# A change to a kernel

A Trainium2 kernel in raw Bass. Each change is traced through the code before it is run; then its result is given, and at the end why.

## The inputs

From the reference program:

~~~python
kernel_name = 'mk_conv_preact_d2_conv_nchw256_r4_2b1e96'
~~~

The reference program's inputs, by name, type and shape:

~~~text
x: float32 [32, 64, 56, 56]
L0_conv_dw_weight: float32 [64, 1, 3, 3]
L0_conv_prelu1_a: float32 [64]
L0_conv_bn1_gamma: float32 [64]
L0_conv_bn1_beta: float32 [64]
L0_conv_bn1_mean: float32 [64]
L0_conv_bn1_var: float32 [64]
L0_conv_pw_weight: float32 [64, 64]
L0_conv_prelu2_a: float32 [64]
L0_conv_bn2_gamma: float32 [64]
L0_conv_bn2_beta: float32 [64]
L0_conv_bn2_mean: float32 [64]
L0_conv_bn2_var: float32 [64]
L1_conv_W: float32 [576, 64]
L1_conv_b: float32 [576]
~~~

## The kernel

This version passes the check below.

~~~python
from contextlib import ExitStack
import concourse.bass as bass
from concourse import mybir
F32 = mybir.dt.float32
BF16 = mybir.dt.bfloat16
FP16 = mybir.dt.float16
U32 = mybir.dt.uint32
ALU = mybir.AluOpType
ACT = mybir.ActivationFunctionType
AX = mybir.AxisListType
P = 128
RING = 4
EPS = 1e-5
def preact_involution_kernel(nc, x, dw, a1, gam1, bet1, mu1, var1, pw, a2, gam2, bet2, mu2, var2, W, b, out):
    B, C, H, WD = x.shape
    KK = 9
    NPIX = H * WD
    TILES = B * C // P
    ROWS = 7
    CH = ROWS * WD
    CHUNKS = H // ROWS
    QUARTERS = CHUNKS // 2
    QP = 2 * CH
    QR = 2 * ROWS
    HP, WP = H + 2, WD + 2
    UNITS = QUARTERS * KK
    SLOTS = 3
    ADDS = 4
    N_GROUP = 2 * NPIX
    assert P == 2 * C and TILES % RING == 0 and UNITS % SLOTS == 0 and CH <= 512
    x_t = x.rearrange("(n s) c h w -> n (s c) (h w)", s=2)
    out_t = out.rearrange("(n s) c h w -> n (s c) (h w)", s=2)
    with ExitStack() as ctx:
        def sb(name, shape, dt):
            return ctx.enter_context(nc.sbuf_tensor(name, shape, dt))
        def sem(name):
            return ctx.enter_context(nc.semaphore(name))
        xb = sb("xb", [P, RING, NPIX], F32)
        signs = sb("signs", [P, HP, WP], BF16)
        q = sb("q", [P, 2, HP, WP], F32)
        mirror = sb("mirror", [P, 2, QUARTERS, ROWS, WP], F32)
        unused = sb("unused", [P, NPIX], BF16)
        ab = sb("ab", [P, 2, 2, CH], BF16)
        relu = sb("relu", [P, 2, CH], F32)
        prod = sb("prod", [P, 2, KK, QP], F32)
        ob = sb("ob", [P, 2, QP], F32)
        st = sb("st", [P, RING, 23], F32)
        ident = sb("ident", [P, P], FP16)
        ident_bf = sb("ident_bf", [P, P], BF16)
        pw_k = sb("pw_k", [P, P], BF16)
        dw_diag = sb("dw_diag", [P, KK, P], BF16)
        pw_block = sb("pw_block", [P, P], BF16)
        pw_a = sb("pw_a", [P, P], BF16)
        pw_b = sb("pw_b", [P, P], BF16)
        ident_f32 = sb("ident_f32", [P, P], F32)
        w_t = sb("w_t", [P, KK, C], F32)
        bias = sb("bias", [P, KK], F32)
        col = sb("col", [P, 35], F32)
        minus_half = sb("minus_half", [P, 2], F32)
        minus_k_terms = sb("minus_k_terms", [P, 1], BF16)
        dws = sb("dws", [P, KK], F32)
        RAW = KK * C + C + 2 * KK + 10
        raw = prod[:, 0, 0, 0:RAW]
        LARGE = KK * C + KK
        w_raw, b_raw = raw[:, 0:KK * C], raw[:, KK * C:LARGE]
        pw_raw, dw_raw = raw[:, LARGE:LARGE + C], raw[:, LARGE + C:LARGE + C + KK]
        prm = raw[:, RAW - 10:RAW]
        tap_ps = ctx.enter_context(nc.psum_tensor("tap_ps", [P, SLOTS, 2, 512], F32))
        dw_ps = ctx.enter_context(nc.psum_tensor("dw_ps", [P, 512], F32))
        pw_ps = ctx.enter_context(nc.psum_tensor("pw_ps", [P, 512], F32))
        A1, GAM1, BET1, MU1, VAR1, A2, GAM2, BET2, MU2, VAR2 = range(10)
        (RS1, RS2,
         S1, SA, T1, S2, T2,
         SG, NTAU, A_SC, B_SC, A_BI, B_BI,
         HALF_T0, NEG_HALF_T0, KEEP_A, KEEP_B, STEP_A, STEP_B, W_A, W_B,
         C1, C2, NEG_K, Z_BI,
         TMP, VE1, VE2,
         SG2, C2_ABS, C1_SG, NEG_KC, Z_BI_SG,
         MEAN_SG, ROOT_SG) = range(35)
        SUM0, SH0, NM0, SQ0, SHV0, VAR0, RP0, R0, ZS, ZB = range(10)
        SUM1, SH1, NM1, SQ1, SHV1, VARIANCE1, RP1, QS, QB, B4, INV1, QS_SG, MEAN1 = range(10, 23)
        sums = sb("sums", [P, 2, 2, CHUNKS], F32)
        scaled = sb("scaled", [P, 2 * CHUNKS], F32)
        def c_(n):
            return col[:, n:n + 1]
        def two(n):
            return col[:, n:n + 2]
        def p_(n):
            return prm[:, n:n + 1]
        params_in, bn2_in, weights_in = sem("params_in"), sem("bn2_in"), sem("weights_in")
        w_in, w_both_in = sem("w_in"), sem("w_both_in")
        ident_ready, pads_ready, half_ready = sem("ident_ready"), sem("pads_ready"), sem("half_ready")
        pool_set, dve_set, act_set = sem("pool_set"), sem("dve_set"), sem("act_set")
        var_eps_ready, rs_ready, signs_ready = sem("var_eps_ready"), sem("rs_ready"), sem("signs_ready")
        bias_ready, w_turned, pw_turned, k_ready, pwk_ready = sem("bias_ready"), sem("w_turned"), sem("pw_turned"), sem("k_ready"), sem("pwk_ready")
        consts_ready, w_copied = sem("consts_ready"), sem("w_copied")
        x_loaded = [sem(f"x_loaded{i}") for i in range(RING)]
        sum0_done, nm0_done, sq0_done, var0_done, r0_done = sem("sum0_done"), sem("nm0_done"), sem("sq0_done"), sem("var0_done"), sem("r0_done")
        signs_done, z_done = sem("signs_done"), sem("z_done")
        sum1_done, nm1_done, sq1_done, var1_done, r1_done = sem("sum1_done"), sem("nm1_done"), sem("sq1_done"), sem("var1_done"), sem("r1_done")
        shuffled = [sem(f"shuffled_{name}") for name in ("mean0", "var0", "mean1", "var1")]
        pow0_done, pow1_done, r0_step, r1_step = sem("pow0_done"), sem("pow1_done"), sem("r0_step"), sem("r1_step")
        last_summed = sem("last_summed")
        q_done, inverse_done, b4_done = sem("q_done"), sem("inverse_done"), sem("b4_done")
        mirrored = [sem("mirrored0"), sem("mirrored1")]
        dw_ready, ab_done, pw_ready, relu_done, y_done, x1_done = (
            sem("dw_ready"), sem("ab_done"), sem("pw_ready"), sem("relu_done"), sem("y_done"), sem("x1_done"))
        taps_ready, prod_done, added = sem("taps_ready"), sem("prod_done"), sem("added")
        folded, mean_added = sem("folded"), sem("mean_added")
        stored = [sem("stored0"), sem("stored1")]
        def wait(eng, s, value):
            if value > 0:
                eng.wait_ge(s, value)
        class Tile:
            def __init__(self, n):
                self.n, self.slot, self.par = n, n % RING, n % 2
                self.first, self.last = n == 0, n == TILES - 1
            def count(self, per, plus=0):
                return self.n * per + plus
            def rounds(self, per=16):
                return (self.n // RING + 1) * per
        def program(step):
            for i in range(-3, TILES + 1):
                step(*(Tile(i + d) if 0 <= i + d < TILES else None for d in range(-1, 4)))
        def due(u, delay, first, every, count, now, later):
            for piece in range(count):
                at = first + every * piece + delay
                tile = now if at < UNITS else later
                if tile and at % UNITS == u:
                    yield tile, piece
        def chunks_due(u, delay, mid, front):
            return due(u, delay, FIRST_CHUNK, CHUNK_EVERY, CHUNKS, front, mid)
        def quarters_due(u, delay, done, taps):
            return due(u, delay, KK, KK, QUARTERS, taps, done)
        def rows3(ap):
            return ap.rearrange("p (a b) -> p a b", b=WD)
        block = ctx.enter_context(nc.Block())
        @block.sync
        def _(sp):
            for n, v in enumerate((a1, gam1, bet1, mu1, var1)):
                sp.dma_start(prm[0:C, n:n + 1], v.rearrange("(c a) -> c a", a=1)).then_inc(params_in, 16)
            sp.dma_start(pw_raw[0:C, :], pw).then_inc(params_in, 16)
            sp.dma_start(dw_raw[0:C, :], dw.rearrange("c a i j -> c (a i j)")).then_inc(params_in, 16)
            sp.dma_start(xb[:, 0, :], x_t[0]).then_inc(x_loaded[0], 16)
            sp.dma_start(w_raw[0:C, :].rearrange("c (k i) -> c k i", k=KK), W.rearrange("(c k) i -> c k i", k=KK)).then_inc(w_in, 16)
            sp.dma_start(b_raw[0:C, :], b.rearrange("(c k) -> c k", k=KK)).then_inc(w_in, 16)
            sp.wait_ge(params_in, 16 * 7)
            sp.wait_ge(bn2_in, 16 * 5)
            sp.dma_start(raw[C:P, LARGE:RAW], raw[0:C, LARGE:RAW]).then_inc(weights_in, 16)
            sp.wait_ge(w_in, 16 * 2)
            sp.dma_start(raw[C:P, 0:LARGE], raw[0:C, 0:LARGE]).then_inc(w_both_in, 16)
            def store(t, qq):
                if t.last and qq == QUARTERS - 1:
                    sp.wait_ge(last_summed, 4)
                else:
                    wait(sp, added, t.count(4 * ADDS, ADDS * (qq + 1)))
                sp.dma_start(out_t[t.n, :, qq * QP:(qq + 1) * QP],
                             ob[:, qq % 2, :]).then_inc(stored[qq % 2], 16)
            def mirror_half(t, half):
                wait(sp, q_done, t.count(2, half + 1))
                for side in range(2):
                    own, other = slice(side * C, side * C + C), slice(P - C - side * C, P - side * C)
                    for qq in range(half * 2, half * 2 + 2):
                        first = (2 * qq + side) * ROWS + 1
                        sp.dma_start(mirror[own, t.par, qq, :, :], q[other, t.par, first:first + ROWS, :]).then_inc(mirrored[half], 16)
            def step(done, taps, mid, front, load):
                if load and not load.first:
                    wait(sp, q_done, load.count(2, -6))
                    sp.dma_start(xb[:, load.slot, :],
                                 x_t[load.n]).then_inc(x_loaded[load.slot], 16)
                for u in range(UNITS):
                    for t, qq in quarters_due(u, OUT_DELAY + 1, done, taps):
                        store(t, qq)
                    for half in range(2):
                        if mid and u == Q_AT[half] + 1:
                            if half == 0:
                                wait(sp, taps_ready, mid.count(UNITS, -UNITS))
                            mirror_half(mid, half)
            program(step)
            for s in stored:
                sp.wait_ge(s, 16 * 2 * TILES)
        @block.gpsimd
        def _(pool):
            pool.memset(minus_half[:], -0.5).then_inc(pool_set, 1)
            pool.memset(ident[:], 0.0).then_inc(pool_set, 1)
            for n, v in enumerate((a2, gam2, bet2, mu2, var2)):
                pool.dma_start(prm[0:C, 5 + n:6 + n], v.rearrange("(c a) -> c a", a=1)).then_inc(bn2_in, 16)
            pool.memset(pw_block[:], 0.0).then_inc(half_ready, 1)
            pool.wait_ge(pool_set, 2)
            pool.affine_select(out=ident[:], in_=ident[:], compare_op=ALU.not_equal, fill=1.0, base=0,
                               pattern=[[-1, P]], channel_multiplier=1).then_inc(ident_ready, 1)
            pool.wait_ge(var_eps_ready, 1)
            pool.tensor_tensor(col[:, RS1:RS2 + 1], col[:, VE1:VE2 + 1], minus_half[:], ALU.pow).then_inc(rs_ready, 1)
            pool.wait_ge(consts_ready, 1)
            def s_(t, n):
                return st[:, t.slot, n:n + 1]
            def rstd(t, shuf, own, other, var, var_done, power, pow_done):
                wait(pool, shuf, t.count(1, 1))
                pool.tensor_scalar(s_(t, var), s_(t, own), s_(t, other), EPS * N_GROUP, ALU.add, ALU.add).then_inc(var_done, 1)
                wait(pool, var_done, t.count(1, 1))
                pool.tensor_tensor(s_(t, power), s_(t, var), minus_half[:, 0:1], ALU.pow).then_inc(pow_done, 1)
            def rstd0(t):
                rstd(t, shuffled[1], SQ0, SHV0, VAR0, var0_done, RP0, pow0_done)
            def rstd1(t):
                rstd(t, shuffled[3], SQ1, SHV1, VARIANCE1, var1_done, RP1, pow1_done)
            def add(dst, a, c):
                return pool.tensor_tensor(dst, a, c, ALU.add).then_inc(added, 1)
            def products(qq):
                return [prod[:, qq % 2, n, :] for n in range(KK)]
            def fold(t, qq):
                wait(pool, prod_done, t.count(UNITS, KK * qq + KK - 1))
                pool.dma_start(prod[:, qq % 2, 0:4, :], prod[:, qq % 2, 4:8, :], accum_op=ALU.add,
                               max_dma_last_dim=4 * QP).then_inc(folded, 16)
            def add23(t, qq):
                pr = products(qq)
                pool.wait_ge(folded, t.count(16 * 4, 16 * (qq + 1)))
                add(pr[2], pr[2], pr[3])
            def add01(t, qq):
                pr = products(qq)
                add(pr[0], pr[0], pr[1])
            def add02(t, qq):
                pr = products(qq)
                pool.wait_ge(added, t.count(4 * ADDS, ADDS * qq + 2))
                add(pr[0], pr[0], pr[2])
            def final(t, qq):
                pr = products(qq)
                wait(pool, mean_added, t.count(4, qq + 1))
                wait(pool, stored[qq % 2], t.count(16 * 2, 16 * (qq // 2)))
                wait(pool, added, t.count(4 * ADDS, ADDS * qq + 3))
                add(ob[:, qq % 2, :], pr[8], pr[0])
            def x1_relu(t, c):
                wait(pool, relu_done, t.count(CHUNKS, c + 1))
                wait(pool, y_done, t.count(CHUNKS, c + 1))
                xc = xb[:, t.slot, c * CH:(c + 1) * CH]
                pool.tensor_tensor(xc, xc, relu[:, c % 2, :], ALU.add).then_inc(x1_done, 1)
            def step(done, taps, mid, front, load):
                for u in range(UNITS):
                    for what, delay in ((fold, 0), (add23, ADD23_DELAY), (add01, ADD01_DELAY), (add02, ADD02_DELAY),
                                        (final, OUT_DELAY)):
                        for t, qq in quarters_due(u, delay, done, taps):
                            if not (t.last and qq == QUARTERS - 1):
                                what(t, qq)
                    for t, c in chunks_due(u, RELU_DELAY, mid, front):
                        x1_relu(t, c)
                    if front and u == R0_AT:
                        rstd0(front)
                    if mid and u == R1_AT:
                        rstd1(mid)
            program(step)
        @block.tensor
        def _(pe):
            pe.wait_ge(ident_ready, 1)
            pe.wait_ge(signs_ready, 2)
            pe.matmul(dw_ps[:, 0:P], pw_block[:], ident_bf[:], start=True, stop=True).then_inc(pw_turned, 1)
            pe.wait_ge(pwk_ready, 1)
            pe.matmul(pw_ps[:, 0:1], pw_k[:], minus_k_terms[:], start=True, stop=True).then_inc(k_ready, 1)
            pe.wait_ge(consts_ready, 1)
            def turn_w():
                pe.wait_ge(bias_ready, 1)
                for k in range(KK):
                    for side in range(2):
                        own = slice(side * C, side * C + C)
                        last = pe.matmul(tap_ps[own, 0, k // 8, (k % 8) * C:(k % 8) * C + C], w_raw[own, k * C:k * C + C],
                                         ident_f32[own, own], start=True, stop=True)
                last.then_inc(w_turned, 1)
            def unit(t, u):
                qq, k = divmod(u, KK)
                wait(pe, prod_done, t.count(UNITS, u + 1 - SLOTS))
                for half in range(2):
                    if u == half * UNITS // 2:
                        pe.wait_ge(mirrored[half], t.count(64, 64))
                for out_side in range(2):
                    for side in range(2):
                        own, to = slice(side * C, side * C + C), slice(out_side * C, out_side * C + C)
                        first = (2 * qq + side) * ROWS + 1
                        moving = q[own, t.par, first:first + ROWS, 1:1 + WD] if side == out_side else mirror[own, t.par, qq, :, 1:1 + WD]
                        mm = pe.matmul(rows3(tap_ps[to, u % SLOTS, side, 0:CH]), w_t[own, k, :], moving, start=True, stop=True)
                mm.then_inc(taps_ready, 1)
            def depthwise(t, c, taps):
                if c == 0 and taps.start == 0:
                    pe.wait_ge(signs_done, t.count(1, 1))
                if taps.start == 0:
                    wait(pe, ab_done, t.count(CHUNKS, c))
                for k in taps:
                    dy, dx = divmod(k, 3)
                    for side in range(2):
                        own = slice(side * C, side * C + C)
                        mm = pe.matmul(rows3(dw_ps[own, 0:CH]), dw_diag[own, k, own],
                                       signs[own, c * ROWS + dy:c * ROWS + dy + ROWS, dx:dx + WD],
                                       start=(k == 0), stop=(k == KK - 1))
                if taps.stop == KK:
                    mm.then_inc(dw_ready, 1)
            def pointwise(t, c):
                pe.wait_ge(ab_done, t.count(CHUNKS, c + 1))
                wait(pe, y_done, t.count(CHUNKS, c))
                for n, pw_n in enumerate((pw_a, pw_b)):
                    for side in range(2):
                        own = slice(side * C, side * C + C)
                        mm = pe.matmul(pw_ps[own, 0:CH], pw_n[own, own], ab[own, c % 2, n, :], start=(n == 0), stop=(n == 1))
                mm.then_inc(pw_ready, 1)
            def step(done, taps, mid, front, load):
                for u in range(UNITS):
                    if mid and mid.first and u == TURN_AT:
                        turn_w()
                    if taps and taps.first and u == 0:
                        pe.wait_ge(w_copied, 1)
                    if taps:
                        unit(taps, u)
                    for t, c in chunks_due(u, 0, mid, front):
                        depthwise(t, c, range(0, 5))
                    for t, c in chunks_due(u, 1, mid, front):
                        depthwise(t, c, range(5, KK))
                    for t, c in chunks_due(u, PW_DELAY, mid, front):
                        pointwise(t, c)
            program(step)
        @block.scalar
        def _(act):
            def acts(o, i, f, **kw):
                return nc.scalar.activation(o, i, f, **kw)
            act.wait_ge(weights_in, 16)
            act.wait_ge(half_ready, 1)
            acts(dws[:], dw_raw, ACT.Sign).then_inc(act_set, 1)
            acts(pw_block[0:C, 0:C], pw_raw[0:C, :], ACT.Sign)
            acts(pw_block[C:P, C:P], pw_raw[C:P, :], ACT.Sign).then_inc(signs_ready, 1)
            def s_(t, n):
                return st[:, t.slot, n:n + 1]
            def conv_act(t, c):
                act.wait_ge(dw_ready, t.count(CHUNKS, c + 1))
                wait(act, pw_ready, t.count(CHUNKS, c - 1))
                acts(ab[:, c % 2, 0, :], dw_ps[:, 0:CH], ACT.Sign, scale=c_(A_SC), bias=c_(A_BI))
                acts(ab[:, c % 2, 1, :], dw_ps[:, 0:CH], ACT.Sign, scale=c_(B_SC), bias=c_(B_BI)).then_inc(ab_done, 1)
            def relu_act(t, c):
                act.wait_ge(pw_ready, t.count(CHUNKS, c + 1))
                wait(act, x1_done, t.count(CHUNKS, c - 1))
                acts(relu[:, c % 2, :], pw_ps[:, 0:CH], ACT.Relu, scale=c_(C2_ABS), bias=c_(NEG_KC),
                     accum_out=sums[:, t.par, 1, c:c + 1]).then_inc(relu_done, 1)
            def sum0(t):
                act.wait_ge(x_loaded[t.slot], t.rounds())
                wait(act, sq1_done, t.count(1, -1))
                acts(unused[:], xb[:, t.slot, :], ACT.Copy, scale=-1.0 / N_GROUP, accum_out=s_(t, SUM0)).then_inc(sum0_done, 1)
            def square0(t):
                act.wait_ge(shuffled[0], t.count(1, 1))
                acts(s_(t, NM0), s_(t, SUM0), ACT.Identity, bias=s_(t, SH0)).then_inc(nm0_done, 1)
                act.wait_ge(nm0_done, t.count(1, 1))
                acts(unused[:], xb[:, t.slot, :], ACT.Square, bias=s_(t, NM0), accum_out=s_(t, SQ0)).then_inc(sq0_done, 1)
            def sum1(t):
                act.wait_ge(y_done, t.count(CHUNKS, CHUNKS))
                act.wait_ge(relu_done, t.count(CHUNKS, CHUNKS))
                wait(act, sum1_done, t.count(1, 0))
                acts(scaled[:], sums[:, t.par, :, :].rearrange("p a b -> p (a b)"), ACT.Copy, scale=c_(MEAN_SG),
                     accum_out=s_(t, SUM1)).then_inc(sum1_done, 1)
            def square1(t, front):
                act.wait_ge(x1_done, t.count(CHUNKS, CHUNKS))
                act.wait_ge(shuffled[2], t.count(1, 1))
                acts(s_(t, NM1), s_(t, SUM1), ACT.Identity, bias=s_(t, SH1)).then_inc(nm1_done, 1)
                act.wait_ge(nm1_done, t.count(1, 1))
                if front:
                    act.wait_ge(sq0_done, front.count(1, 1))
                else:
                    wait(act, sq1_done, t.count(1, 0))
                acts(unused[:], xb[:, t.slot, :], ACT.Square, scale=c_(SG2), bias=s_(t, NM1), accum_out=s_(t, SQ1)).then_inc(sq1_done, 1)
            def sign0(t):
                wait(act, dw_ready, t.count(CHUNKS))
                acts(signs[:, 1:1 + H, 1:1 + WD], rows3(xb[:, t.slot, :]), ACT.Sign, bias=s_(t, NM0)).then_inc(signs_done, 1)
            def affine0(t):
                act.wait_ge(pow0_done, t.count(1, 1))
                acts(s_(t, R0), s_(t, RP0), ACT.Copy, scale=c_(ROOT_SG)).then_inc(r0_step, 1)
                act.wait_ge(r0_step, t.count(1, 1))
                acts(s_(t, ZS), s_(t, R0), ACT.Identity, bias=c_(SG2))
                acts(s_(t, ZB), s_(t, NM0), ACT.Identity, scale=s_(t, R0), bias=c_(Z_BI_SG)).then_inc(r0_done, 1)
                act.wait_ge(r0_done, t.count(1, 1))
                acts(xb[:, t.slot, :], xb[:, t.slot, :], ACT.Identity, scale=s_(t, ZS), bias=s_(t, ZB)).then_inc(z_done, 1)
            def q_pass(t):
                if t.first:
                    act.wait_ge(bias_ready, 1)
                act.wait_ge(pow1_done, t.count(1, 1))
                acts(s_(t, QS), s_(t, RP1), ACT.Copy, scale=float(N_GROUP) ** 0.5).then_inc(r1_step, 1)
                acts(s_(t, MEAN1), s_(t, NM1), ACT.Copy, scale=-1.0)
                act.wait_ge(r1_step, t.count(1, 1))
                acts(s_(t, QS_SG), s_(t, QS), ACT.Copy, scale=c_(SG2))
                acts(s_(t, QB), s_(t, NM1), ACT.Copy, scale=s_(t, QS)).then_inc(r1_done, 1)
                act.wait_ge(r1_done, t.count(1, 1))
                wait(act, prod_done, t.count(UNITS, -UNITS))
            def q_half(t, half):
                a, z = half * H // 2, (half + 1) * H // 2
                acts(q[:, t.par, 1 + a:1 + z, 1:1 + WD], rows3(xb[:, t.slot, :])[:, a:z, :], ACT.Identity,
                     scale=s_(t, QS_SG), bias=s_(t, QB)).then_inc(q_done, 1)
            def centre_bias(t):
                act.wait_ge(inverse_done, t.count(1, 1))
                acts(s_(t, B4), s_(t, INV1), ACT.Identity, bias=bias[:, 4:5]).then_inc(b4_done, 1)
            def add_mean(t, qq):
                act.wait_ge(prod_done, t.count(UNITS, KK * qq + KK))
                acts(prod[:, qq % 2, 8, :], prod[:, qq % 2, 8, :], ACT.Identity, bias=s_(t, MEAN1)).then_inc(mean_added, 1)
            sum0(Tile(0))
            square0(Tile(0))
            act.wait_ge(pads_ready, 2)
            sign0(Tile(0))
            act.wait_ge(consts_ready, 1)
            def step(done, taps, mid, front, load):
                for u in range(UNITS):
                    for t, qq in quarters_due(u, MEAN_DELAY, done, taps):
                        add_mean(t, qq)
                    for t, c in chunks_due(u, AB_DELAY, mid, front):
                        conv_act(t, c)
                    for t, c in chunks_due(u, PW_DELAY, mid, front):
                        relu_act(t, c)
                    if front:
                        for at, what in ((SUM0_AT, sum0), (SQUARE0_AT, square0), (SIGN0_AT, sign0), (AFFINE0_AT, affine0)):
                            if u == at and not (front.first and what is not affine0):
                                what(front)
                    if mid and u == SUM1_AT:
                        sum1(mid)
                    if mid and u == B4_AT + 1:
                        centre_bias(mid)
                    if mid and u == SQUARE1_AT:
                        square1(mid, front)
                    if mid and u == Q_AT[0]:
                        q_pass(mid)
                    for half in range(2):
                        if mid and u == Q_AT[half]:
                            q_half(mid, half)
            program(step)
        @block.vector
        def _(dve):
            v = nc.vector
            steps = [0]
            def then(ins):
                steps[0] += 1
                ins.then_inc(dve_set, 1)
                dve.wait_ge(dve_set, steps[0])
            def s_(t, n):
                return st[:, t.slot, n:n + 1]
            PAIR = [i ^ 1 for i in range(32)]
            def shuffle(t, ready, own, other, shuf):
                wait(dve, ready, t.count(1, 1))
                v.stream_shuffle(s_(t, other), s_(t, own), PAIR).then_inc(shuf, 1)
            def mean0(t):
                shuffle(t, sum0_done, SUM0, SH0, shuffled[0])
            def var0(t):
                shuffle(t, sq0_done, SQ0, SHV0, shuffled[1])
            def mean1(t):
                shuffle(t, sum1_done, SUM1, SH1, shuffled[2])
            def var1(t):
                shuffle(t, sq1_done, SQ1, SHV1, shuffled[3])
            v.memset(signs[:], 0.0).then_inc(pads_ready, 1)
            v.memset(q[:], 0.0).then_inc(pads_ready, 1)
            dve.wait_ge(weights_in, 16)
            v.tensor_scalar(c_(VE1), p_(VAR1), EPS, None, ALU.add)
            v.tensor_scalar(c_(VE2), p_(VAR2), EPS, None, ALU.add).then_inc(var_eps_ready, 1)
            dve.wait_ge(ident_ready, 1)
            v.tensor_copy(ident_bf[:], ident[:]).then_inc(signs_ready, 1)
            dve.wait_ge(act_set, 1)
            for k in range(KK):
                v.tensor_scalar(dw_diag[:, k, :], ident[:], dws[:, k:k + 1], None, ALU.mult)
            dve.wait_ge(rs_ready, 1)
            for g, be, mu, rs, s, t in ((GAM1, BET1, MU1, RS1, S1, T1), (GAM2, BET2, MU2, RS2, S2, T2)):
                then(v.tensor_tensor(c_(s), p_(g), c_(rs), ALU.mult))
                then(v.tensor_tensor(c_(TMP), c_(s), p_(mu), ALU.mult))
                then(v.tensor_tensor(c_(t), p_(be), c_(TMP), ALU.subtract))
            then(v.tensor_tensor(c_(SA), c_(S1), p_(A1), ALU.mult))
            mean0(Tile(0))
            then(v.tensor_scalar(c_(SG), c_(S1), 0.0, 2.0, ALU.is_ge, ALU.mult))
            then(v.tensor_scalar(c_(SG), c_(SG), -1.0, None, ALU.add))
            then(v.tensor_scalar(c_(NTAU), c_(SA), 0.0, -2.0, ALU.is_ge, ALU.mult))
            then(v.tensor_scalar(c_(NTAU), c_(NTAU), 1.0, None, ALU.add))
            then(v.tensor_tensor(two(A_SC), two(S1), two(SG), ALU.mult))
            then(v.tensor_scalar(two(A_BI), two(SG), c_(T1), None, ALU.mult))
            then(v.tensor_scalar(c_(HALF_T0), c_(T1), 0.0, 0.5, ALU.is_equal, ALU.mult))
            v.tensor_scalar(c_(NEG_HALF_T0), c_(HALF_T0), -1.0, None, ALU.mult)
            v.tensor_scalar(two(KEEP_A), two(A_BI), 0.0, None, ALU.is_le)
            v.tensor_scalar(c_(TMP), c_(HALF_T0), -1.0, 1.0, ALU.mult, ALU.add)
            then(v.tensor_scalar(two(STEP_A), two(A_SC), 0.0, c_(HALF_T0), ALU.not_equal, ALU.mult))
            v.tensor_scalar(two(W_A), two(SG), c_(TMP), None, ALU.mult)
            v.scalar_tensor_tensor(c_(A_BI), c_(A_SC), c_(NEG_HALF_T0), c_(A_BI), ALU.mult, ALU.add)
            then(v.scalar_tensor_tensor(c_(B_BI), c_(B_SC), c_(HALF_T0), c_(B_BI), ALU.mult, ALU.add))
            v.tensor_tensor(two(A_SC), two(A_SC), two(KEEP_A), ALU.mult)
            v.tensor_tensor(two(STEP_A), two(STEP_A), two(SG), ALU.mult)
            then(v.tensor_scalar(c_(NEG_K), c_(T1), 0.0, None, ALU.is_gt))
            then(v.scalar_tensor_tensor(c_(NEG_K), c_(T1), 0.0, c_(NEG_K), ALU.is_lt, ALU.subtract))
            then(v.tensor_tensor(c_(NEG_K), c_(NEG_K), c_(STEP_A), ALU.add))
            then(v.tensor_tensor(minus_k_terms[:], c_(NEG_K), c_(STEP_B), ALU.add))
            then(v.tensor_tensor(c_(C1), c_(S2), p_(A2), ALU.mult))
            then(v.tensor_tensor(c_(C2), c_(S2), c_(C1), ALU.subtract))
            dve.wait_ge(pw_turned, 1)
            v.tensor_copy(pw_k[:], dw_ps[:, 0:P]).then_inc(pwk_ready, 1)
            v.tensor_scalar(pw_a[:], dw_ps[:, 0:P], c_(W_A), None, ALU.mult)
            v.tensor_scalar(pw_b[:], dw_ps[:, 0:P], c_(W_B), None, ALU.mult)
            dve.wait_ge(k_ready, 1)
            then(v.tensor_copy(c_(NEG_K), pw_ps[:, 0:1]))
            then(v.tensor_tensor(c_(TMP), c_(NEG_K), c_(C1), ALU.mult))
            then(v.tensor_tensor(c_(Z_BI), c_(T2), c_(TMP), ALU.add))
            then(v.tensor_scalar(c_(SG2), c_(C2), 0.0, 2.0, ALU.is_ge, ALU.mult))
            then(v.tensor_scalar(c_(SG2), c_(SG2), -1.0, None, ALU.add))
            then(v.tensor_tensor(c_(C2_ABS), c_(C2), c_(SG2), ALU.mult))
            v.tensor_tensor(c_(NEG_KC), c_(NEG_K), c_(C2_ABS), ALU.mult)
            v.tensor_tensor(c_(C1_SG), c_(C1), c_(SG2), ALU.mult)
            v.tensor_scalar(c_(ROOT_SG), c_(SG2), float(N_GROUP) ** 0.5, None, ALU.mult)
            v.tensor_scalar(c_(MEAN_SG), c_(SG2), -1.0 / N_GROUP, None, ALU.mult)
            v.tensor_tensor(c_(Z_BI_SG), c_(Z_BI), c_(SG2), ALU.mult).then_inc(consts_ready, 1)
            dve.wait_ge(consts_ready, 1)
            dve.wait_ge(pads_ready, 2)
            var0(Tile(0))
            dve.wait_ge(w_both_in, 16)
            v.tensor_copy(ident_f32[:], ident[:])
            v.tensor_copy(bias[:], b_raw).then_inc(bias_ready, 1)
            def copy_w():
                dve.wait_ge(w_turned, 1)
                v.tensor_copy(w_t[:, 0:8, :].rearrange("p k c -> p (k c)"), tap_ps[:, 0, 0, :])
                v.tensor_copy(w_t[:, 8, :], tap_ps[:, 0, 1, 0:C]).then_inc(w_copied, 1)
            def x1_linear(t, c):
                if c == 0:
                    dve.wait_ge(z_done, t.count(1, 1))
                dve.wait_ge(relu_done, t.count(CHUNKS, c + 1))
                xc = xb[:, t.slot, c * CH:(c + 1) * CH]
                v.scalar_tensor_tensor(xc, pw_ps[:, 0:CH], c_(C1_SG), xc, ALU.mult, ALU.add,
                                       accum_out=sums[:, t.par, 0, c:c + 1]).then_inc(y_done, 1)
            def centre_bias(t):
                wait(dve, r1_step, t.count(1, 1))
                v.reciprocal(s_(t, INV1), s_(t, QS)).then_inc(inverse_done, 1)
            def product(t, u):
                qq, k = divmod(u, KK)
                n = PLACE[k]
                dy, dx = divmod(k, 3)
                if u == 0:
                    dve.wait_ge(q_done, t.count(2, 2))
                if u == 4:
                    dve.wait_ge(b4_done, t.count(1, 1))
                if k == 0:
                    wait(dve, folded, t.count(16 * 4, 16 * (qq - 1)))
                elif n in FREED:
                    wait(dve, added, t.count(4 * ADDS, ADDS * (qq - 2) + FREED[n]))
                dve.wait_ge(taps_ready, t.count(UNITS, u + 1))
                r = qq * QR + dy
                v.scalar_tensor_tensor(
                    prod[:, qq % 2, n, :].rearrange("p (j a b) -> p j a b", j=2, b=WD),
                    tap_ps[:, u % SLOTS, :, 0:CH].rearrange("p j (a b) -> p j a b", b=WD),
                    s_(t, B4) if k == 4 else bias[:, k:k + 1],
                    q[:, t.par, r:r + QR, dx:dx + WD].rearrange("p (j a) b -> p j a b", j=2),
                    ALU.add, ALU.mult).then_inc(prod_done, 1)
            def last_quarter(t):
                b_ = (QUARTERS - 1) % 2
                pr = prod[:, b_, :, :]
                dve.wait_ge(prod_done, t.count(UNITS, UNITS))
                v.tensor_tensor(pr[:, 0:4, :], pr[:, 0:4, :], pr[:, 4:8, :], ALU.add).then_inc(last_summed, 1)
                dve.wait_ge(last_summed, 1)
                v.tensor_tensor(pr[:, 0:2, :], pr[:, 0:2, :], pr[:, 2:4, :], ALU.add).then_inc(last_summed, 1)
                dve.wait_ge(last_summed, 2)
                v.tensor_tensor(pr[:, 0, :], pr[:, 0, :], pr[:, 1, :], ALU.add).then_inc(last_summed, 1)
                dve.wait_ge(last_summed, 3)
                dve.wait_ge(mean_added, t.count(4, QUARTERS))
                dve.wait_ge(stored[b_], t.count(16 * 2, 16))
                v.tensor_tensor(ob[:, b_, :], pr[:, 8, :], pr[:, 0, :], ALU.add).then_inc(last_summed, 1)
            def step(done, taps, mid, front, load):
                for u in range(UNITS):
                    if mid and mid.first and u == TURN_AT + 2:
                        copy_w()
                    for t, c in chunks_due(u, X1_DELAY, mid, front):
                        x1_linear(t, c)
                    if taps:
                        product(taps, u)
                    for at, who, what in ((MEAN0_AT, front, mean0), (VAR0_AT, front, var0), (MEAN1_AT, mid, mean1),
                                          (VAR1_AT, mid, var1), (B4_AT, mid, centre_bias)):
                        if u == at and who and not (who.first and what in (mean0, var0)):
                            what(who)
            program(step)
            last_quarter(Tile(TILES - 1))
FIRST_CHUNK = 13
CHUNK_EVERY = 4
PW_DELAY = 6
AB_DELAY = 2
X1_DELAY = 9
RELU_DELAY = 11
TURN_AT = 27
SUM0_AT = 1
MEAN0_AT = 1
SQUARE0_AT = 5
VAR0_AT = 7
R0_AT = 9
SIGN0_AT = 9
AFFINE0_AT = 14
SUM1_AT = 18
MEAN1_AT = 15
SQUARE1_AT = 18
VAR1_AT = 21
R1_AT = 23
Q_AT = (23, 26)
B4_AT = 29
MEAN_DELAY = 2
ADD23_DELAY = 8
ADD01_DELAY = 9
ADD02_DELAY = 10
OUT_DELAY = 14
PLACE = (4, 5, 6, 7, 3, 1, 2, 0, 8)
FREED = {3: 1, 1: 2, 2: 3, 0: 4, 8: 4}
_INS = ["x", "L0_conv_dw_weight", "L0_conv_prelu1_a", "L0_conv_bn1_gamma", "L0_conv_bn1_beta", "L0_conv_bn1_mean",
        "L0_conv_bn1_var", "L0_conv_pw_weight", "L0_conv_prelu2_a", "L0_conv_bn2_gamma", "L0_conv_bn2_beta",
        "L0_conv_bn2_mean", "L0_conv_bn2_var", "L1_conv_W", "L1_conv_b"]
def kernel(**inputs):
    import numpy as _np
    import concourse.bacc as _bacc
    from concourse import mybir as _mybir
    from concourse.bass_utils import run_bass_kernel_spmd as _run
    nc = _bacc.Bacc("TRN2", target_bir_lowering=False, num_devices=1)
    arrays, args = {}, []
    for name in _INS:
        a = _np.ascontiguousarray(inputs[name])
        arrays[f"in_{name}_dram"] = a
        args.append(nc.dram_tensor(f"in_{name}_dram", a.shape, _mybir.dt.from_np(a.dtype), kind="ExternalInput").ap())
    shape = inputs["x"].shape
    args.append(nc.dram_tensor("out_0_dram", shape, _mybir.dt.from_np(_np.dtype("float32")), kind="ExternalOutput").ap())
    preact_involution_kernel(nc, *args)
    r = _run(nc, [arrays], core_ids=[0])
    return r.results[0]["out_0_dram"]
~~~

## The check

Each version is built for the chip and then run in the instruction-level simulator with its race detector on. The run must end, and the outputs must be finite and agree with the reference within bounds. A version can fail by a data race, a semaphore race, a deadlock, NaN or inf, wrong values, a read of memory that it has not written, or a refusal by the build. The simulator fills memory that was never written with NaN and refuses most reads of bytes that still belong to an earlier tile. The race detector takes semaphore waits and drains, with what follows from them, as order. Queue order serves between TensorE's matmuls and transposes, except in the row-tile case below; on another engine it does not order a compute instruction's write after an earlier compute instruction's read, whatever the distance. It also counts as data races, when nothing orders them, two engines on one PSUM bank and 32-partition quadrant, reads included; two matmuls from different row tiles of one tiling mode into one bank and quadrant; and two Pool instructions in which different Q7 cores both read or both write the same 16 partitions, the cores being counted from each operand's start partition. A wait on an engine's compute instruction covers its earlier compute instructions. Most reads of SBUF or PSUM bytes last written under another tensor's name are refused, padding included.

## Change 1, to the kernel above

~~~diff
--- before.py
+++ after.py
@@ -26,6 +26,9 @@
     UNITS = QUARTERS * KK
     SLOTS = 3
     ADDS = 4
+    BUFS = 3
+    PLANES = 8
+    PAIR_K = KK - 1
     N_GROUP = 2 * NPIX
     assert P == 2 * C and TILES % RING == 0 and UNITS % SLOTS == 0 and CH <= 512
     x_t = x.rearrange("(n s) c h w -> n (s c) (h w)", s=2)
@@ -42,7 +45,7 @@
         unused = sb("unused", [P, NPIX], BF16)
         ab = sb("ab", [P, 2, 2, CH], BF16)
         relu = sb("relu", [P, 2, CH], F32)
-        prod = sb("prod", [P, 2, KK, QP], F32)
+        prod = sb("prod", [P, BUFS, PLANES, QP], F32)
         ob = sb("ob", [P, 2, QP], F32)
         st = sb("st", [P, RING, 23], F32)
         ident = sb("ident", [P, P], FP16)
@@ -106,7 +109,7 @@
         dw_ready, ab_done, pw_ready, relu_done, y_done, x1_done = (
             sem("dw_ready"), sem("ab_done"), sem("pw_ready"), sem("relu_done"), sem("y_done"), sem("x1_done"))
         taps_ready, prod_done, added = sem("taps_ready"), sem("prod_done"), sem("added")
-        folded, mean_added = sem("folded"), sem("mean_added")
+        folded, paired = sem("folded"), sem("paired")
         stored = [sem("stored0"), sem("stored1")]
         def wait(eng, s, value):
             if value > 0:
@@ -122,6 +125,10 @@
         def program(step):
             for i in range(-3, TILES + 1):
                 step(*(Tile(i + d) if 0 <= i + d < TILES else None for d in range(-1, 4)))
+        def quarter(t, qq):
+            return t.n * QUARTERS + qq
+        def planes(g):
+            return [prod[:, g % BUFS, n, :] for n in range(PLANES)]
         def due(u, delay, first, every, count, now, later):
             for piece in range(count):
                 at = first + every * piece + delay
@@ -131,7 +138,7 @@
         def chunks_due(u, delay, mid, front):
             return due(u, delay, FIRST_CHUNK, CHUNK_EVERY, CHUNKS, front, mid)
         def quarters_due(u, delay, done, taps):
-            return due(u, delay, KK, KK, QUARTERS, taps, done)
+            return due(u, delay, 0, KK, QUARTERS, taps, done)
         def rows3(ap):
             return ap.rearrange("p (a b) -> p a b", b=WD)
         block = ctx.enter_context(nc.Block())
@@ -153,7 +160,7 @@
                 if t.last and qq == QUARTERS - 1:
                     sp.wait_ge(last_summed, 4)
                 else:
-                    wait(sp, added, t.count(4 * ADDS, ADDS * (qq + 1)))
+                    wait(sp, added, ADDS * (quarter(t, qq) + 1))
                 sp.dma_start(out_t[t.n, :, qq * QP:(qq + 1) * QP],
                              ob[:, qq % 2, :]).then_inc(stored[qq % 2], 16)
             def mirror_half(t, half):
@@ -205,29 +212,32 @@
                 rstd(t, shuffled[3], SQ1, SHV1, VARIANCE1, var1_done, RP1, pow1_done)
             def add(dst, a, c):
                 return pool.tensor_tensor(dst, a, c, ALU.add).then_inc(added, 1)
-            def products(qq):
-                return [prod[:, qq % 2, n, :] for n in range(KK)]
             def fold(t, qq):
-                wait(pool, prod_done, t.count(UNITS, KK * qq + KK - 1))
-                pool.dma_start(prod[:, qq % 2, 0:4, :], prod[:, qq % 2, 4:8, :], accum_op=ALU.add,
-                               max_dma_last_dim=4 * QP).then_inc(folded, 16)
-            def add23(t, qq):
-                pr = products(qq)
-                pool.wait_ge(folded, t.count(16 * 4, 16 * (qq + 1)))
-                add(pr[2], pr[2], pr[3])
-            def add01(t, qq):
-                pr = products(qq)
-                add(pr[0], pr[0], pr[1])
-            def add02(t, qq):
-                pr = products(qq)
-                pool.wait_ge(added, t.count(4 * ADDS, ADDS * qq + 2))
-                add(pr[0], pr[0], pr[2])
+                g = quarter(t, qq)
+                wait(pool, prod_done, KK * g + 6)
+                pool.dma_start(prod[:, g % BUFS, 3:6, :], prod[:, g % BUFS, 0:3, :], accum_op=ALU.add,
+                               max_dma_last_dim=6 * QP).then_inc(folded, 16)
+            def add67(t, qq):
+                g = quarter(t, qq)
+                pr = planes(g)
+                pool.wait_ge(paired, g + 1)
+                add(pr[6], pr[6], pr[7])
+            def add45(t, qq):
+                g = quarter(t, qq)
+                pr = planes(g)
+                pool.wait_ge(folded, 16 * (g + 1))
+                add(pr[4], pr[4], pr[5])
+            def add36(t, qq):
+                g = quarter(t, qq)
+                pr = planes(g)
+                pool.wait_ge(added, ADDS * g + 1)
+                add(pr[3], pr[3], pr[6])
             def final(t, qq):
-                pr = products(qq)
-                wait(pool, mean_added, t.count(4, qq + 1))
+                g = quarter(t, qq)
+                pr = planes(g)
                 wait(pool, stored[qq % 2], t.count(16 * 2, 16 * (qq // 2)))
-                wait(pool, added, t.count(4 * ADDS, ADDS * qq + 3))
-                add(ob[:, qq % 2, :], pr[8], pr[0])
+                pool.wait_ge(added, ADDS * g + 3)
+                add(ob[:, qq % 2, :], pr[3], pr[4])
             def x1_relu(t, c):
                 wait(pool, relu_done, t.count(CHUNKS, c + 1))
                 wait(pool, y_done, t.count(CHUNKS, c + 1))
@@ -235,7 +245,7 @@
                 pool.tensor_tensor(xc, xc, relu[:, c % 2, :], ALU.add).then_inc(x1_done, 1)
             def step(done, taps, mid, front, load):
                 for u in range(UNITS):
-                    for what, delay in ((fold, 0), (add23, ADD23_DELAY), (add01, ADD01_DELAY), (add02, ADD02_DELAY),
+                    for what, delay in ((fold, FOLD_DELAY), (add67, ADD67_DELAY), (add45, ADD45_DELAY), (add36, ADD36_DELAY),
                                         (final, OUT_DELAY)):
                         for t, qq in quarters_due(u, delay, done, taps):
                             if not (t.last and qq == QUARTERS - 1):
@@ -265,7 +275,11 @@
                 last.then_inc(w_turned, 1)
             def unit(t, u):
                 qq, k = divmod(u, KK)
-                wait(pe, prod_done, t.count(UNITS, u + 1 - SLOTS))
+                before = t.count(UNITS, u - SLOTS)
+                if before % KK == PAIR_K:
+                    wait(pe, paired, before // KK + 1)
+                else:
+                    wait(pe, prod_done, before + 1)
                 for half in range(2):
                     if u == half * UNITS // 2:
                         pe.wait_ge(mirrored[half], t.count(64, 64))
@@ -388,9 +402,6 @@
             def centre_bias(t):
                 act.wait_ge(inverse_done, t.count(1, 1))
                 acts(s_(t, B4), s_(t, INV1), ACT.Identity, bias=bias[:, 4:5]).then_inc(b4_done, 1)
-            def add_mean(t, qq):
-                act.wait_ge(prod_done, t.count(UNITS, KK * qq + KK))
-                acts(prod[:, qq % 2, 8, :], prod[:, qq % 2, 8, :], ACT.Identity, bias=s_(t, MEAN1)).then_inc(mean_added, 1)
             sum0(Tile(0))
             square0(Tile(0))
             act.wait_ge(pads_ready, 2)
@@ -398,8 +409,6 @@
             act.wait_ge(consts_ready, 1)
             def step(done, taps, mid, front, load):
                 for u in range(UNITS):
-                    for t, qq in quarters_due(u, MEAN_DELAY, done, taps):
-                        add_mean(t, qq)
                     for t, c in chunks_due(u, AB_DELAY, mid, front):
                         conv_act(t, c)
                     for t, c in chunks_due(u, PW_DELAY, mid, front):
@@ -519,37 +528,44 @@
                 v.reciprocal(s_(t, INV1), s_(t, QS)).then_inc(inverse_done, 1)
             def product(t, u):
                 qq, k = divmod(u, KK)
-                n = PLACE[k]
                 dy, dx = divmod(k, 3)
                 if u == 0:
                     dve.wait_ge(q_done, t.count(2, 2))
                 if u == 4:
                     dve.wait_ge(b4_done, t.count(1, 1))
+                g = quarter(t, qq)
                 if k == 0:
-                    wait(dve, folded, t.count(16 * 4, 16 * (qq - 1)))
-                elif n in FREED:
-                    wait(dve, added, t.count(4 * ADDS, ADDS * (qq - 2) + FREED[n]))
+                    wait(dve, folded, 16 * (g - BUFS + 1))
+                if k == 3:
+                    wait(dve, added, ADDS * (g - BUFS + 1))
                 dve.wait_ge(taps_ready, t.count(UNITS, u + 1))
                 r = qq * QR + dy
+                psum = tap_ps[:, u % SLOTS, :, 0:CH]
+                place = psum if k == PAIR_K else prod[:, g % BUFS, k, :].rearrange("p (j n) -> p j n", j=2)
                 v.scalar_tensor_tensor(
-                    prod[:, qq % 2, n, :].rearrange("p (j a b) -> p j a b", j=2, b=WD),
-                    tap_ps[:, u % SLOTS, :, 0:CH].rearrange("p j (a b) -> p j a b", b=WD),
+                    place.rearrange("p j (a b) -> p j a b", b=WD),
+                    psum.rearrange("p j (a b) -> p j a b", b=WD),
                     s_(t, B4) if k == 4 else bias[:, k:k + 1],
                     q[:, t.par, r:r + QR, dx:dx + WD].rearrange("p (j a) b -> p j a b", j=2),
                     ALU.add, ALU.mult).then_inc(prod_done, 1)
+            def pair(t, qq):
+                g = quarter(t, qq)
+                dve.wait_ge(prod_done, KK * (g + 1))
+                into = prod[:, g % BUFS, PLANES - 1, :].rearrange("p (j n) -> p j n", j=2)
+                v.scalar_tensor_tensor(into, tap_ps[:, (KK * g + PAIR_K) % SLOTS, :, 0:CH], s_(t, MEAN1), into,
+                                       ALU.add, ALU.add).then_inc(paired, 1)
             def last_quarter(t):
-                b_ = (QUARTERS - 1) % 2
-                pr = prod[:, b_, :, :]
-                dve.wait_ge(prod_done, t.count(UNITS, UNITS))
-                v.tensor_tensor(pr[:, 0:4, :], pr[:, 0:4, :], pr[:, 4:8, :], ALU.add).then_inc(last_summed, 1)
+                ob_n, g = (QUARTERS - 1) % 2, quarter(t, QUARTERS - 1)
+                pr = prod[:, g % BUFS, :, :]
+                dve.wait_ge(paired, g + 1)
+                v.tensor_tensor(pr[:, 0:3, :], pr[:, 0:3, :], pr[:, 3:6, :], ALU.add).then_inc(last_summed, 1)
                 dve.wait_ge(last_summed, 1)
-                v.tensor_tensor(pr[:, 0:2, :], pr[:, 0:2, :], pr[:, 2:4, :], ALU.add).then_inc(last_summed, 1)
+                v.tensor_tensor(pr[:, 0:2, :], pr[:, 0:2, :], pr[:, 6:8, :], ALU.add).then_inc(last_summed, 1)
                 dve.wait_ge(last_summed, 2)
                 v.tensor_tensor(pr[:, 0, :], pr[:, 0, :], pr[:, 1, :], ALU.add).then_inc(last_summed, 1)
                 dve.wait_ge(last_summed, 3)
-                dve.wait_ge(mean_added, t.count(4, QUARTERS))
-                dve.wait_ge(stored[b_], t.count(16 * 2, 16))
-                v.tensor_tensor(ob[:, b_, :], pr[:, 8, :], pr[:, 0, :], ALU.add).then_inc(last_summed, 1)
+                dve.wait_ge(stored[ob_n], t.count(16 * 2, 16))
+                v.tensor_tensor(ob[:, ob_n, :], pr[:, 2, :], pr[:, 0, :], ALU.add).then_inc(last_summed, 1)
             def step(done, taps, mid, front, load):
                 for u in range(UNITS):
                     if mid and mid.first and u == TURN_AT + 2:
@@ -558,6 +574,8 @@
                         x1_linear(t, c)
                     if taps:
                         product(taps, u)
+                    for t, qq in quarters_due(u, KK, done, taps):
+                        pair(t, qq)
                     for at, who, what in ((MEAN0_AT, front, mean0), (VAR0_AT, front, var0), (MEAN1_AT, mid, mean1),
                                           (VAR1_AT, mid, var1), (B4_AT, mid, centre_bias)):
                         if u == at and who and not (who.first and what in (mean0, var0)):
@@ -585,13 +603,11 @@
 R1_AT = 23
 Q_AT = (23, 26)
 B4_AT = 29
-MEAN_DELAY = 2
-ADD23_DELAY = 8
-ADD01_DELAY = 9
-ADD02_DELAY = 10
-OUT_DELAY = 14
-PLACE = (4, 5, 6, 7, 3, 1, 2, 0, 8)
-FREED = {3: 1, 1: 2, 2: 3, 0: 4, 8: 4}
+FOLD_DELAY = 6
+ADD67_DELAY = 11
+ADD45_DELAY = 18
+ADD36_DELAY = 20
+OUT_DELAY = 22
 _INS = ["x", "L0_conv_dw_weight", "L0_conv_prelu1_a", "L0_conv_bn1_gamma", "L0_conv_bn1_beta", "L0_conv_bn1_mean",
         "L0_conv_bn1_var", "L0_conv_pw_weight", "L0_conv_prelu2_a", "L0_conv_bn2_gamma", "L0_conv_bn2_beta",
         "L0_conv_bn2_mean", "L0_conv_bn2_var", "L1_conv_W", "L1_conv_b"]
~~~

### Trace

1. The diff, in order.
   - New constants BUFS=3, PLANES=8, PAIR_K=8. `prod` becomes [P,3,8,QP].
   - `mean_added` is replaced by `paired`. Helpers `quarter` and `planes` are added, and `quarters_due` now starts at 0.
   - The SP store waits `added` at ADDS*(g+1).
   - Pool gets a new fold (planes 0:3 into 3:6), add67, add45, add36 and final.
   - The PE slot wait is on `paired` or `prod_done`. ACT loses `add_mean`.
   - DVE product k=8 writes PSUM in place, `pair` is new, and `last_quarter` is rewritten.
   - New delays are 6, 11, 18, 20, 22. PLACE and FREED go.

2. Sizes. `CH <= 512` holds with 56x56 images (inferred from ROWS=7 and the bank layout): CH=392, QP=784, QUARTERS=4, UNITS=36. `prod` grows from 56,448 to 75,264 bytes. The main tensors are xb 50,176, prod 75,264, q 26,912, mirror 12,992, signs 6,728, unused 6,272, ob 6,272, and about 13,700 for the rest. The total is near 198,300 bytes, against about 212,992 usable. It fits.

3. Does the alias `raw` at plane 0 of buffer 0 get overwritten too early, since k=0 now writes it first? The first product waits `taps_ready`. Unit 0 waits `w_copied`, which follows `w_turned`, and that follows `bias_ready`. The reads of `w_raw`, `b_raw` and `prm` all lie before these. RAW=668 is below 784. Closed.

4. PSUM slots. In `unit`, `before` for tile 0 at u=0 is -3, so the wait is skipped. At u=11, `before` is 8, `8 % 9 == PAIR_K`, and PE waits `paired >= 1`. `pair(0)` is due at u=9, after product 9, and reads slot (0+8)%3=2, which is the slot of unit 8 and unit 11. For quarter 3, `pair` lands at u=0 of the next step on tile `done`, and unit 2 of the next tile needs `before=35`, `paired >= 4`. Product 0 needs only unit 0, so there is no cycle.

5. Operands. Product 8 writes fp32 to PSUM from one PSUM and one SBUF tensor, and `pair` has one PSUM input. By the Trainium skill's PSUM page, VectorE writes of 4-byte dtypes are legal, and only a second PSUM tensor input would be lost. `MEAN1` is written by ACT before `q_done`, and DVE waits `q_done` at u=0. It is rewritten four tiles later, after a `prod_done` wait in `q_pass` that covers the earlier `pair`. Closed.

6. Fold. It waits `prod_done >= 9g+6`, so planes 0..5 are written. fold(0) is at unit 6, fold(1) at 15, and add45(0) at 18. So `pool.wait_ge(folded, 16 * (g + 1))` for g=0 is issued with fold(1) possibly in flight on the same semaphore. Does anything make fold(1) wait for fold(0)? Of products 9..14 only product 9 has a `folded` wait, at 16*(1-2), which is skipped. add67(0) waits only `paired`. Nothing orders them. The DMA page says that two DMAs in flight on one semaphore can pass a wait before the earlier has fully landed. This is a possible semaphore race. Whether per-queue handling of completions in the simulator hides it is not shown.

7. The numbering of `added`. Each of the four adds increments it once, in Pool's issue order. For piece qq the due units are 9qq+11 (add67), 9qq+18 (add45), 9qq+20 (add36), 9qq+22 (final). At one unit the tuple order is fold, add67, add45, add36, final.
   - u=11: add67(0), value 1.
   - u=18: add45(0), value 2.
   - u=20: add67(1) is due at 9+11=20 and add36(0) at 20. add67 stands earlier in the tuple, so add67(1) gives 3 and add36(0) gives 4.
   - u=22: final(0), value 5.
   - u=27: add45(1), 6. u=29: add67(2), 7, then add36(1), 8. u=31: final(1), 9.
   
   So final(g) is increment 4g+5, while the waits count it as 4g+4.

8. Who depends on those counts?
   - add36(0) waits `added >= 1`, which is add67(0). It also reads plane 3, which the fold wrote, and add45(0) waited for that fold earlier on Pool. For g=1 it waits 5, while add67(1) is 3, so that is satisfied safely.
   - final(0) waits `ADDS * g + 3` = 3. That is add67(1), not add36(0). final reads `pr[3]`, which add36(0) has just written as increment 4. The wait does not cover the producer.
   - The SP store of quarter 0 waits `ADDS * (quarter(t, qq) + 1)` = 4. That is add36(0). final(0), which writes `ob[:, 0, :]`, is 5. The store DMA on SP may therefore read `ob` with nothing ordering it after final's write. On the first quarter those bytes have never been written.
   - Product k=3 of g=3 waits `ADDS * (3-3+1)` = 4, yet final(0) at 5 reads plane 3 of buffer 0, so DVE may overwrite it unordered.

9. Does another wait repair the store? In `store`, the only wait is on `added`, apart from the last tile's last quarter. SP's earlier waits do not follow final(0). At steady state, quarter g behaves the same: store(g) needs 4g+4 and gets add36(g), with final(g) at 4g+5. Crossing a tile changes nothing, as 9g counts straight through the steps. Open and unrepaired.

10. Correction to a possible doubt about timing: after add36(0) at u=20 Pool has only final(0) at 22, since `x1_relu` falls at u=24, 28, 32, 0, 4, 8, 12 and 16. So the store's read and final's write would run at nearly the same time, an overlap rather than a benign late read.

11. `last_quarter`. It waits `paired >= g+1`, then sums 0:3 with 3:6, 0:2 with 6:8, 0 with 1, and finally plane 2 with 0. Every plane is counted once. `stored[1] >= 32n+16` covers store qq=1. The arithmetic is right.

12. Weighing. The off-by-one in `added` leaves the store against final's `ob` write, and final against add36, unordered on every schedule, from the first quarter on. The shared `folded` semaphore is a second fault, met slightly earlier in program order but less certain to be reported. A read of unwritten `ob` could be refused instead. The forecast is a data race, with the semaphore race as the nearest alternative.

Verdict before the run: it fails with a data race (chance of passing: 4 in 100).

### Result

The version failed with a semaphore race.

~~~text
SemaphoreRace: Pool (I-486) waits for semaphore $160 folded >= 16, which can be met by Pool (I-467) (incremented it to 16) and also by Pool (I-481) (incremented it to 32): on hardware the wait may pass after either.
~~~

## Trying a fix

Step 6 found this: `folded >= 16` is the add45 wait of quarter 0, and I-467 and I-481 are fold(0) and fold(1). Each buffer needs its own count. Steps 7 to 9 also hold: add67(g+1) must follow final(g), so `ADD67_DELAY` must exceed `OUT_DELAY - KK`.

~~~diff
--- before.py
+++ after.py
@@ -110,5 +110,5 @@
             sem("dw_ready"), sem("ab_done"), sem("pw_ready"), sem("relu_done"), sem("y_done"), sem("x1_done"))
         taps_ready, prod_done, added = sem("taps_ready"), sem("prod_done"), sem("added")
-        folded, paired = sem("folded"), sem("paired")
+        folded, paired = [sem(f"folded{i}") for i in range(BUFS)], sem("paired")
         stored = [sem("stored0"), sem("stored1")]
         def wait(eng, s, value):
@@ -217,5 +217,5 @@
                 wait(pool, prod_done, KK * g + 6)
                 pool.dma_start(prod[:, g % BUFS, 3:6, :], prod[:, g % BUFS, 0:3, :], accum_op=ALU.add,
-                               max_dma_last_dim=6 * QP).then_inc(folded, 16)
+                               max_dma_last_dim=6 * QP).then_inc(folded[g % BUFS], 16)
             def add67(t, qq):
                 g = quarter(t, qq)
@@ -226,5 +226,5 @@
                 g = quarter(t, qq)
                 pr = planes(g)
-                pool.wait_ge(folded, 16 * (g + 1))
+                pool.wait_ge(folded[g % BUFS], 16 * (g // BUFS + 1))
                 add(pr[4], pr[4], pr[5])
             def add36(t, qq):
@@ -536,5 +536,5 @@
                 g = quarter(t, qq)
                 if k == 0:
-                    wait(dve, folded, 16 * (g - BUFS + 1))
+                    wait(dve, folded[g % BUFS], 16 * (g // BUFS))
                 if k == 3:
                     wait(dve, added, ADDS * (g - BUFS + 1))
@@ -605,5 +605,5 @@
 B4_AT = 29
 FOLD_DELAY = 6
-ADD67_DELAY = 11
+ADD67_DELAY = 14
 ADD45_DELAY = 18
 ADD36_DELAY = 20
~~~

fold(g+3), the next increment on a buffer's semaphore, follows both waits for fold(g): add45(g) on Pool, and product 0 of g+3 through `prod_done`. With delay 14, add67(1) falls at unit 23, after final(0) at 22, so the four adds count 4g+1 to 4g+4. Two more semaphores are needed and no SBUF. The remaining risk is a fault hidden behind the first, perhaps in the PSUM write or in `last_quarter`; none was found. Chance of passing: 88 in 100.

The patched version passed the check.

The run confirms the patch as a whole, though not on a chip: it cures the race, and the folds may still overlap. "Each buffer needs its own count" is too strict: holding fold(g+1) back until fold(g)'s full count has been waited for would also cure it, but would end that overlap. The delay, untested alone, mends the `added` counts and gives up three units of add67's lead. "Steps 7 to 9 also hold" is too wide: step 8's g=3 overwrite is ordered through `x1_done`. "add67(g+1) must follow final(g)" holds only while the adds share one counter with these counts.

## Why change 1 failed

The check refuses a counted wait on DMAs when a further DMA's increment is ordered neither after the wait nor after the increments that it counted. Before the change, fold(0) at u=9 was waited for at u=17 and fold(1) came at u=18. A chip would be exposed too: the Trainium skill's DMA page says that 16 engines each post +1, so add45 could read planes 4 and 5 before fold(0) landed.

The trace in hindsight. Step 6 found the exact pair and the page's rule, then left it open: "Whether per-queue handling of completions in the simulator hides it is not shown." The check names semaphore races, so an ambiguous 16 was enough. Step 12 then demoted it as "less certain to be reported", although it is fixed by issue order and met before any store or final.

The `added` fault of steps 7 to 9 stands by recount, though no run shows it alone: final(0) is increment 5, while the store waits for 4. The k=3 product wait is short by the same one. Step 8's example of it, though, is wrong for g=3: `x1_linear` for chunk 2 comes just before that product at u=30 and waits `relu_done`, whose `relu_act` waited `x1_done` from the `x1_relu` that Pool issues at u=24, after final(0) at u=22. That chain orders final(0) before the overwrite. Step 7's 4g+5 fails for quarter 2 of the last tile: the skipped add67 makes final 4g+4.

Step 12 also called final against add36 unordered. No semaphore wait covers that read for final(0) in the failing version, as step 8 found; in the patched version increment 4g+3 is add36(g), so final's wait does. A fault on the chip is not established: both are Pool instructions on the same partitions, and the GPSIMD page says a core starts the next instruction after finishing its own share; its stated hazard is between different cores.

To carry over. When a change lengthens the distance between a DMA and the wait on its shared semaphore, compare it with the spacing of the DMAs: if the next one is ordered neither after the wait nor after the completion of the DMAs that the wait counts, the count is ambiguous, in the checker and on the chip.
